# A change to a kernel

A Trainium2 kernel in raw Bass for eight cores. Each change is traced through the code before it is run; then its result is given, and at the end why.

## The inputs

From the reference program:

~~~python
kernel_name = 'mk_recurrent_d2_jaxref_r8_0ba7a1'
~~~

The reference program's inputs, by name, type and shape, before any split over the cores:

~~~text
L0_attn_x: float32 [4, 256, 512]
L0_attn_wq: float32 [512, 512]
L0_attn_wk: float32 [512, 512]
L0_attn_wv: float32 [512, 512]
L0_attn_wo: float32 [512, 512]
L0_ffn_gate_w: float32 [8, 512]
L0_ffn_gate_b: float32 [8]
L0_ffn_expert_w: float32 [8, 512, 512]
L0_ffn_expert_b: float32 [8, 512]
L1_attn_w_qkv: float32 [768, 512]
L1_attn_b_qkv: float32 [768]
L1_attn_w_dense: float32 [512, 512]
L1_attn_b_dense: float32 [512]
L1_ffn_router_w: float32 [4, 512]
L1_ffn_A: float32 [4, 16, 512]
L1_ffn_B: float32 [4, 512, 16]
~~~

## The kernel

This version passes the check below. Parts that the changes do not touch are left out, as marked.

~~~python
from collections import namedtuple
from contextlib import ExitStack
import numpy as np
import concourse.bass as bass
from concourse import mybir
from concourse.alu_op_type import AluOpType as ALU
F32 = mybir.dt.float32
F16 = mybir.dt.float16
BF16 = mybir.dt.bfloat16
U32 = mybir.dt.uint32
ACT = mybir.ActivationFunctionType
AX = mybir.AxisListType
CORES = 8
BATCH, SEQ, C = 4, 256, 512
P = 128
TILES = SEQ // P
CH = C // P
QT = (TILES, 1)
HEADS, HD = 32, 16
KV_HEADS = 8
GROUP = 4
PAIRS = GROUP // 2
GROUPS = HEADS // GROUP
BLK = 64
MAXROW = 3 * HD
FLAG = MAXROW + 2
BIG = 32768.0
VW = 2 * HD + 1
EXPERTS = 8
RANK, LORA = 16, 4
# ... lines 31 to 33 left out
STEPS = 3 * CH
FIRST = 5
WHOLE = 2
XS, WS = 16.0, 128.0
OUT = 1.0 / (XS * WS)
W_QKV0, W_QKV1 = 1536, 768
LATE = W_QKV0 // 512
UNITS = EXPERTS + 1
ROUTER_AT = EXPERTS
# ... lines 43 to 51 stand in the diff
    ctx = ExitStack()
    with ctx:
        def sb(name, shape, dt=F32):
            return ctx.enter_context(nc.sbuf_tensor(name, shape, dt))
        def ps(name, shape, dt=F32):
            return ctx.enter_context(nc.psum_tensor(name, shape, dt))
        w_all = sb("w_all", [P, EXPERTS, 2, CH, 512], F16)
# ... lines 59 to 64 stand in the diff
        slots = sb("slots", [P, SLOTS, SLOT])
        const = sb("const", [P, W_CONST])
# ... lines 67 to 73 stand in the diff
        upper = sb("upper", [P, P], F16)
        mask_qk = sb("mask_qk", [P, P], BF16)
        mask_kq = sb("mask_kq", [P, P], BF16)
        minus_half = sb("minus_half", [P, TILES])
        x0 = sb("x0", [P, TILES, C])
        xn = sb("xn", [P, TILES, C])
        ffn = sb("ffn", [P, TILES, C])
        th = xn
        result = ffn[:, 0, :]
        stats = sb("stats", [P, TILES, 6])
        mv = sb("mv", [P, TILES, 2])
# ... lines 85 to 92 stand in the diff
        ks0, ks1 = sb("ks0", [P, TILES, HEADS, BLK], F16), sb("ks1", [P, TILES, KV_HEADS, 2, BLK], F16)
        ks = [ks0[:], ks1[:].rearrange("p t h r k -> p t (h r) k")]
        y_split = ks0[:].rearrange("p t h k -> p (t h k)")[:, 0:2 * TILES * C].rearrange("p (i t n) -> p i t n", i=2, t=TILES)
        vs = [sb("vs0", [P, TILES, HEADS, VW], F16), sb("vs1", [P, TILES, KV_HEADS, VW], F16)]
# ... lines 97 to 101 left out
        p32 = sb("p32", [P, 4 * 512])
        rot, cosx = p32, p32[:, W_QKV1:2 * W_QKV1]
        p_his = sb("p_his", [P, 2, 3 * 512], F16)
        p_hi = [p_his[:, i, :] for i in range(2)]
        x32T = p_his[:].rearrange("p i n -> p (i n)").bitcast(F32)[:, 0:CH * SEQ].rearrange("p (c n) -> p c n", c=CH)
        p_lo = sb("p_lo", [P, 3 * 512], F16)
# ... lines 108 to 110 left out
        recip = sb("recip", [P, TILES, GROUP])
# ... lines 112 to 116 left out
        chosen = sb("chosen", [P, TILES, EXPERTS], F16)
# ... lines 118 to 132 left out
        mid = sb("mid", [P, LORA * RANK])
# ... lines 134 to 139 left out
        psO = ps("psO", [P, 512])
        tT = psT[:, :].bitcast(F16)
        o_ps = psO[:, 0:TILES * GROUP * (HD + 1)].rearrange("p (t h v) -> p t h v", t=TILES, h=GROUP)
        both = """x_in xn bn mv var rstd xt_ps xt_hi xt_lo proj small rope v_hi v_lo qk_hi qk_again qk_lo cleared logits top top_at top_f
# ... lines 144 to 153 stand in the diff
        def block_of(e):
            return (e + LATE) % EXPERTS
        def weight(name, dst, src, at, width):
            step = SLOT // width
# ... lines 158 to 163 left out
        for part in range(3):
# ... lines 165 to 168 left out
        for e in range(EXPERTS):
            weight(f"exp{e}", w_all[:, block_of(e)], a["w_exp"][e], 0, 512)
        weight("o0", w_o0, a["w_o0"], 0, C)
        weight("kv1", w_qkv1, a["w_kv1"], 512, 256)
        weight("q1", w_qkv1, a["w_q1"], 0, 512)
# ... lines 174 to 182 stand in the diff
            return dst, slot[:, 0:dst.shape[2]]
# ... lines 184 to 190 stand in the diff
            def until(self, up_to):
                lo, self.count = self.count, max(self.count, up_to)
                return range(lo, self.count)
        def heads(x, lo, hi):
            return x[:, lo:hi].rearrange("p (h d) -> p h d", d=HD)
        def stacks(l, t, part):
            if part == 1:
                return ks0[:, t] if l == 0 else ks1[:, t]
            return qs[0][:, t] if l == 0 else qs[1][:, 0, part // 2 * HEADS // 2:(part // 2 + 1) * HEADS // 2]
        def stacked(l, part, lo, hi):
            src = heads(rot, lo, hi)
            return src.unsqueeze(2).broadcast_to([P, KV_HEADS, 2, HD]) if l == 1 and part == 1 else src
# ... lines 203 to 205 left out
        def number0(t, part):
            return TILES * part + t
        def done(l, t):
            return t + 1 if l == 0 else TILES - t
        def maxima_before(n):
# ... lines 211 to 256 stand in the diff
        K_AT = PAIRS * SEQ
        def turned_queries(l):
            w = P * QT[l]
# ... lines 260 to 262 left out
        def queries(x, pair):
            return qT[x.group % 2][:, pair, :] if x.layer == 0 else qT1[:, x.group, pair, :]
        def keys(x, pair):
# ... lines 266 to 292 left out
        def chunked(x):
            return x is not None and x.group % 2 == 1
        @block.sync
# ... lines 296 to 314 stand in the diff
            pool.affine_select(out=mask_qk[:], in_=mask_qk[:], compare_op=ALU.is_ge, fill=NEG, base=0,
                               pattern=[[-1, P]], channel_multiplier=1).then_inc(s["masks"], 1)
            pool.affine_select(out=mask_kq[:], in_=mask_kq[:], compare_op=ALU.is_ge, fill=NEG, base=0,
                               pattern=[[1, P]], channel_multiplier=-1).then_inc(s["masks"], 1)
# ... lines 319 to 326 left out
            def clear_keys():
                pool.wait_ge(s["expert"], UNITS)
                pool.memset(w_all[:, LATE].rearrange("p a c n -> p (a c n)").bitcast(F32), 0.0).then_inc(s["off_diag"], 1)
            clear(0)
            pool.iota(iota, [[int(XS), SEQ]], base=0, channel_multiplier=0, allow_small_or_imprecise_dtypes=True)
            pool.memset(upper[:], XS).then_inc(s["upper"], 1)
# ... lines 333 to 345 stand in the diff
                        m = number0(t, part)
                        lo, hi = 512 * m, 512 * (m + 1)
                    else:
                        m, lo, hi = PROJ1[t, part]
                    pool.wait_ge(s[f"qk_hi{l}"], m + 1)
                    dst, src, low = stacks(l, t, part), stacked(l, part, lo, hi), (2 if part == 1 else 1) * HD
                    pool.tensor_tensor(dst[..., low:low + HD], src, dst[..., 0:HD], ALU.subtract).then_inc(s[f"qk_lo{l}"], 1)
            def low_parts(x):
                w = low_share(x)
# ... lines 355 to 360 stand in the diff
                pool.wait_ge(s["gather"], 2)
                pool.memset(ffn[:], 0.0).then_inc(s["ffn_in"], 1)
                for x in these:
                    low_parts(x)
                clear_keys()
            def run1(these):
# ... lines 367 to 381 stand in the diff
                    act.activation(dst[:, 0], src, ACT.Copy, scale=WS).then_inc(s["w_hi"], 1)
            def job(bank, kind, *at):
                ps = bank_of[bank]
                half = ps.bitcast(F16)
                if kind in ("weights", "high"):
                    split(*at)
                elif kind == "turn":
                    l, t = at
                    act.wait_ge(s[f"xt_ps{l}"], done(l, t))
                    if l == 0:
                        act.activation(x32T[:, :, t * P:(t + 1) * P], ps.rearrange("p (c n) -> p c n", c=CH),
                                       ACT.Copy, scale=XS * WS).then_inc(s["x_32"], 1)
                    act.activation(xT[:, 0, :, t * P:(t + 1) * P], ps.rearrange("p (c n) -> p c n", c=CH),
                                   ACT.Copy, scale=XS).then_inc(s[f"xt_hi{l}"], 1)
                elif kind == "proj":
# ... lines 397 to 405 left out
                    elif l == 0:
                        act.wait_ge(s["v_ps"], t + 1)
                        act.activation(vs[0][:, t, :, 0:HD], heads(ps, 0, 512), ACT.Copy, scale=OUT).then_inc(s["v_hi0"], 1)
                    elif part == 1:
                        act.wait_ge(s["proj1"], PROJ1[t, part][0] + 1)
                        act.activation(vs[1][:, t, :, 0:HD], heads(ps, 128, 256), ACT.Copy, scale=OUT).then_inc(s["v_hi1"], 1)
                elif kind == "stack":
                    l, t, part = at
                    if l == 0:
                        m = number0(t, part)
                        lo, hi = 512 * m, 512 * (m + 1)
                    else:
                        m, lo, hi = PROJ1[t, part]
# ... lines 419 to 429 stand in the diff
                        last = act.activation(xs[0][c][:], psBW[:, c // 2, SEQ * (c % 2):SEQ * (c % 2 + 1)], ACT.Copy)
                    last.then_inc(s["xs_hi"], 1)
                elif kind == "chosen":
                    act.wait_ge(s["chosen_T"], 1)
                    act.activation(permT[:], half[:, 0:TILES * SEQ].rearrange("p (t n) -> p t n", t=TILES), ACT.Copy, scale=XS * WS).then_inc(s["permT"], 1)
                    act.activation(chosenT[:], half[0:EXPERTS, TILES * SEQ:(TILES + 1) * SEQ], ACT.Copy, scale=XS).then_inc(s["chosenT"], 1)
                elif kind == "split_y":
                    t, = at
                    act.wait_ge(s["mixed"], UNITS - 1 + t)
                    act.activation(y_split[:, 0, t, :], ffn[:, t, :], ACT.Copy, scale=OUT).then_inc(s["y_hi"], 1)
# ... lines 440 to 461 left out
            def turned(x):
                act.wait_ge(s["t1"], x.n + 1)
                act.activation(qT[x.group % 2][:], turned_queries(x.layer), ACT.Copy)
                if x.n > 1:
                    act.wait_ge(s["st"], x.n - 1)
                dst, src = kT[x.group % 2], tT[:, K_AT:K_AT + PAIRS * SEQ].rearrange("p (j n) -> p j n", j=PAIRS)
                act.activation(dst[BLK:P, :, 1, :], src[BLK:P], ACT.Copy).then_inc(s["q_t"], 1)
# ... lines 469 to 471 left out
            def softmax(x, part):
                n, w = x.n, score_banks(x.layer)
                scale = HD ** -0.5 if x.layer == 0 else 1.0 / HD
                src = scores_place(x).rearrange("p a n -> p (a n)")
                if part == 0:
                    act.wait_ge(s["st"], n + 1)
                    if n > 1:
                        act.wait_ge(s["pv"], last_in_high_place(x))
                    act.activation(high_place(x), src, ACT.Exp, scale=scale).then_inc(s["p_hi"], 1)
                else:
                    if n:
                        act.wait_ge(s["p_lo"], last_in_place(x))
                    if last_in_place(x) > SHARED[0]:
                        act.wait_ge(s["p_lo_rest"], sum(m < last_in_place(x) for m in SHARED))
                    act.activation(exact_place(x), src, ACT.Exp, scale=scale).then_inc(s["p32"], 1)
            def chunk_hi(x):
                l, c = x.layer, x.group // 2
# ... lines 489 to 501 stand in the diff
                    if k + 2 < GROUPS:
                        turned(these[k + 2])
                    if k > 2 and k % 2 == 1:
# ... lines 505 to 516 stand in the diff
                for k in range(GROUPS + 1):
                    if k:
# ... lines 519 to 525 left out
                    for x in beside1.get(k, []) if k else []:
                        job(*x)
# ... lines 528 to 534 stand in the diff
                dve.wait_ge(s["const"], 16)
                dve.wait_ge(s[name], value)
            so_far = Pieces()
            def split(up_to):
                for i in so_far.until(up_to):
                    dst, src = piece(i)
                    dve.wait_ge(s["w_hi"], halves(i + 1))
                    dve.scalar_tensor_tensor(out=dst[:, 1], in0=src, scalar=WS, in1=dst[:, 0],
                                             op0=ALU.mult, op1=ALU.subtract).then_inc(s["w_lo"], 1)
# ... lines 544 to 551 left out
            def norm_x(l, t):
                dve.wait_ge(s[f"rstd{l}"], done(l, t))
                dve.tensor_scalar(xn[:, t, :], x0[:, t, :], mv[:, t, 0:1], rstd[:, t:t + 1],
                                  ALU.subtract, ALU.mult).then_inc(s[f"xn{l}"], 1)
# ... lines 556 to 610 left out
            def gates():
# ... lines 612 to 619 left out
                dve.tensor_scalar(r_gate[:], r_exp[:], r_rec[:, 0:1], LORA_SCALE * OUT * XS,
                                  ALU.mult, ALU.mult).then_inc(s["r_gate"], 1)
                dve.wait_ge(s["r_gate"], 1)
                dve.wait_ge(s["mid_raw"], 1)
                each = mid[:].rearrange("p (e r) -> p e r", e=LORA)
                dve.tensor_tensor(each, each, r_gate[:].unsqueeze(2).broadcast_to([P, LORA, RANK]), ALU.mult).then_inc(s["mid"], 1)
                dve.wait_ge(s["mid"], 1)
                dve.tensor_copy(mid16[:, 0, :], mid[:]).then_inc(s["mid_hi"], 1)
# ... lines 628 to 633 stand in the diff
                    dve.memset(ks[l][:, 1, :, FLAG], 0.0)
                    if l == 0:
                        dve.memset(qs[l][:, 0, :, FLAG], 0.0)
                    last_ = dve.memset(qs[l][:, QT[l] - 1, :, FLAG], BIG)
                last_.then_inc(s["flags"], 1)
            def job(bank, kind, *at):
# ... lines 640 to 647 stand in the diff
                    t, = at
                    norm_var(1, t, t + 1, done(1, t))
                elif kind == "norm1":
                    norm_x(1, *at)
                elif kind == "turn":
                    l, t = at
                    tok = slice(t * P, (t + 1) * P)
                    dve.wait_ge(s[f"xt_hi{l}"], done(l, t))
                    dve.scalar_tensor_tensor(out=xT[:, 1, :, tok], in0=ps.rearrange("p (c n) -> p c n", c=CH), scalar=XS,
                                             in1=xT[:, 0, :, tok], op0=ALU.mult, op1=ALU.subtract).then_inc(s[f"xt_lo{l}"], 1)
# ... lines 658 to 665 left out
                elif kind == "gather" and at[0] == 1:
                    dve.wait_ge(s["gather"], 2)
# ... lines 668 to 672 left out
                elif kind == "choose":
                    (choose, route)[at[0]]()
                elif kind == "split_y":
                    t, = at
# ... lines 677 to 682 stand in the diff
                    l, t, part = at
                    if l == 0 and part < 2:
                        m = number0(t, part)
                        dst = rot[:, 512 * m:512 * (m + 1)]
                        dve.wait_ge(s["rot"], number0(t, part) + 1)
                        dve.scalar_tensor_tensor(out=dst, in0=ps, scalar=rope0[:, t, 0:1], in1=dst,
                                                 op0=ALU.mult, op1=ALU.add).then_inc(s["rope0"], 1)
                    if l == 1:
                        n_h, half = KV_HEADS if part == 1 else HEADS // 2, HD // 2
                        w = HD * n_h
                        m, at_lo, at_hi = PROJ1[t, part]
                        dst = heads(rot, at_lo, at_hi)
# ... lines 695 to 697 left out
                        for lo in (0, half):
                            hi = half - lo
                            last_ = dve.tensor_tensor(dst[:, :, lo:lo + half], heads(ps, 0, w)[:, :, hi:hi + half],
# ... lines 701 to 739 left out
                    dve.tensor_tensor(x0[:, t, :], x0[:, t, :], ffn[:, t, :], ALU.add).then_inc(s["resid"], 1)
# ... lines 741 to 769 left out
                dve.tensor_copy(dst[0:BLK, :, 0, :], src[0:BLK]).then_inc(s["k_t"], 1)
# ... lines 771 to 780 left out
                    dve.tensor_reduce(out, src, AX.X, ALU.max, negate=True).then_inc(s["s_max"], 1)
            def outputs(x):
# ... lines 783 to 792 left out
                dst = attn[l][:, :, at:at + GROUP * HD].rearrange("p t (h d) -> p t h d", d=HD)
                dve.tensor_tensor(dst, o_ps[:, 0:w, :, 0:HD], recip[:, 0:w].unsqueeze(3).broadcast_to([P, w, GROUP, HD]),
                                  ALU.mult).then_inc(s[f"attn{l}"], 1)
            def low_rest(x):
                lo, hi = low_share(x), 512 * score_banks(x.layer)
                dve.wait_ge(s["p32"], x.n + 1)
                dve.wait_ge(s["pv"], last_low(x))
                dve.tensor_tensor(low_place(x)[:, lo:hi], exact_place(x)[:, lo:hi], high_place(x)[:, lo:hi],
                                  ALU.subtract).then_inc(s["p_lo_rest"], 1)
            def chunk_lo(x):
                l, c = x.layer, x.group // 2
                dve.wait_ge(s[f"at_hi{l}"], c + 1)
                dve.scalar_tensor_tensor(out=aT[l][:, 1, c, :], in0=turned_chunk(l), scalar=XS, in1=aT[l][:, 0, c, :],
                                         op0=ALU.mult, op1=ALU.subtract).then_inc(s[f"at_lo{l}"], 1)
            loaded = []
# ... lines 808 to 818 stand in the diff
                loaded.append(dve.value_load(first[0:1, 0:1], min_val=1, max_val=EXPERTS))
                for k in range(GROUPS):
# ... lines 821 to 829 left out
                    split(split_by[2 * k + 2])
                    job(0, "expert", k)
                    if k:
# ... lines 833 to 843 stand in the diff
                    if k + 1 < GROUPS:
                        maxima(these[k + 1])
# ... lines 846 to 852 left out
                    if k < GROUPS:
                        for x in beside1.get(k, []):
                            job(*x)
                outputs(these[GROUPS - 1])
# ... lines 857 to 884 stand in the diff
                at = slice(t * P, (t + 1) * P)
                steps = [(c, i, j) for c in range(CH) for i, j in ((0, 0), (0, 1), (1, 0))]
                for c, i, j in steps[slice(*part)]:
                    last_ = pe.matmul(out, lhs[:, i, c, at], w[:, j, c, lo:lo + out.shape[1]], start=start and (c, i, j) == steps[0],
                                      stop=(c, i, j) == steps[-1])
                return last_
            def whole_product(out, t):
                pe.wait_ge(s["x_32"], t + 1)
                at = slice(t * P, (t + 1) * P)
                for c in range(CH):
                    if c % 2 == 0:
                        pe.wait_ge(*staged(c // 2))
                    last_ = pe.matmul(out, x32T[:, c, at], piece(c // 2)[1][:, c % 2, :], start=c == 0, stop=c == CH - 1)
                return last_
            def unit_product(out, u):
# ... lines 900 to 902 left out
                for c, i, j in steps:
                    last_ = pe.matmul(out, xs[i][c][:, at], w[:, j, c, :], start=(c, i, j) == steps[0], stop=(c, i, j) == steps[-1])
# ... lines 905 to 916 left out
            def turn_qk(x):
                g, n = x.group, x.n
                if g == 0:
                    pe.wait_ge(s["qk_lo0"], 2 * TILES)
                    pe.wait_ge(s["qk_again0"], 2 * TILES)
                    pe.wait_ge(s["cleared0"], 1)
                    pe.wait_ge(s["flags"], 1)
                if n > 1:
                    pe.wait_ge(s["qm_t"], n - 1)
                turn_q(x)
                for t in range(TILES):
                    for j in range(PAIRS):
                        at, h = K_AT + j * SEQ + t * P, GROUP * g + 2 * j
                        last = pe.transpose(tT[:, at:at + P], ks0[:, t, h:h + 2, :].rearrange("p h k -> p (h k)"), ident16[:])
                last.then_inc(s["t1"], 1)
# ... lines 932 to 1054 left out
            def job(bank, kind, *at, lo=0, hi=STEPS):
# ... lines 1056 to 1058 left out
                half = ps.bitcast(F16)
# ... lines 1060 to 1066 left out
                if kind == "turn":
                    l, t = at
                    pe.wait_ge(s[f"xn{l}"], done(l, t))
                    for c in range(CH):
                        last_ = pe.transpose(ps[:, c * P:(c + 1) * P], xn[:, t, c * P:(c + 1) * P], ident32)
                    last_.then_inc(s[f"xt_ps{l}"], 1)
                elif kind == "small":
                    l, = at
                    pe.wait_ge(s["w_lo"], halves(until["small"]))
                    pe.wait_ge(s[f"xt_lo{l}"], TILES)
                    for i in range(QT[l]):
                        width = EXPERTS if l == 0 else W_SMALL - ROUTER_AT
                        last_ = product(ps[:, width * i:width * (i + 1)], xT, i + TILES - QT[l], w_small, (0, ROUTER_AT)[l])
                    last_.then_inc(s[f"small{l}"], 1)
                elif kind == "proj":
# ... lines 1082 to 1089 stand in the diff
                            last_.then_inc(s["v_ps"] if part == 2 else s["proj0"], 1)
                    else:
                        w, row, b_at, w_at = (256, B_KV, 0, 512) if part == 1 else (256, B_Q, 128 * part, 128 * part)
                        pe.wait_ge(s["w_lo"], halves(until["kv1" if part == 1 else "q1"]))
                        pe.wait_ge(s["xt_lo1"], done(1, t))
                        add_row(ps[:, 0:w], row, b_at)
                        product(ps[:, 0:w], xT, t, w_qkv1, w_at, start=False).then_inc(s["proj1"], 1)
                elif kind == "ranks":
                    pe.wait_ge(s["chosen"], 1)
# ... lines 1099 to 1106 left out
                    for k in range(TILES):
                        last_ = pe.matmul(ps[:, EXPERTS * TILES:EXPERTS * (TILES + 1)], ones[:], below[:, k, :], start=k == 0, stop=k == TILES - 1)
# ... lines 1109 to 1165 left out
                elif kind == "queries":
# ... lines 1167 to 1170 left out
                    for j in range(HEADS // 4):
                        h = HEADS // 2 * hf + 2 * j
                        last_ = pe.transpose(half[:, j * P:(j + 1) * P], qs[1][:, 0, h:h + 2, :].rearrange("p h k -> p (h k)"), ident16[:])
                    last_.then_inc(s["queries1"], 1)
                elif kind == "keys":
# ... lines 1176 to 1178 left out
                    for h in range(KV_HEADS // 2):
                        for t in range(TILES):
                            last_ = pe.transpose(half[:, h * SEQ + t * P:h * SEQ + (t + 1) * P],
                                                 ks1[:, t, KV_HEADS // 2 * hf + h].rearrange("p r k -> p (r k)"), ident16[:])
                    last_.then_inc(s["keys1"], 1)
                elif kind == "mid":
                    pe.wait_ge(s["mid_lo"], 1)
                    pe.wait_ge(s["p32"], TILES * GROUPS - 1)
                    pe.transpose(half[:, 0:P], mid16[:].rearrange("p a n -> p (a n)"), ident16[:]).then_inc(s["mid_ps"], 1)
                elif kind == "delta":
                    pe.wait_ge(s["w_lo"], halves(N))
                    pe.wait_ge(s["s_max"], maxima_before(TILES * GROUPS))
                    pe.wait_ge(s["midT"], 1)
                    for j in range(2):
                        last_ = pe.matmul(ps, midT[0:(P, P // 2)[j], :], w_b[0:(P, P // 2)[j], j, :], start=j == 0, stop=j == 1)
                    last_.then_inc(s["delta"], 1)
                elif kind == "out1":
                    pe.wait_ge(s["at_lo1"], hi // 3)
                    last_ = product(ps, aT[1], 0, w_o1, 0, start=False, part=(lo, hi))
                    if hi == STEPS:
# ... lines 1199 to 1212 stand in the diff
                    if k + 1 < GROUPS:
                        pe.wait_ge(s["k_t"], k + 2)
                    turn_q(these[k]).then_inc(s["t2"], 1)
                    if k + 1 < GROUPS:
                        scores(these[k + 1], 0, 2)
                    if k + 2 < GROUPS:
                        turn_qk(these[k + 2])
                    if k > 2 and k % 2 == 1:
                        turn_chunk(these[k - 2])
# ... lines 1222 to 1227 stand in the diff
                job(7, "expert", EXPERTS)
                values(these[GROUPS - 1])
                job(out0_bank(1), "out0", 1)
                turn_chunk(these[GROUPS - 1])
                job(y_bank(1), "y", 1)
            def run1(these):
                pe.wait_ge(s["at_lo0"], CH)
# ... lines 1235 to 1259 left out
                mid, delta = beside1[GROUPS]
# ... lines 1261 to 1267 left out
            def out1_bias(bank, _):
                pe.wait_ge(s["s_max"], maxima_before(TILES * GROUPS))
# ... lines 1270 to 1276 stand in the diff
    v = {k: np.asarray(w) for k, w in inputs.items()}
    rows = np.arange(W_QKV1).reshape(KV_HEADS, GROUP + 2, HD)
    order = np.concatenate([rows[:, :GROUP].ravel(), rows[:, GROUP].ravel(), rows[:, GROUP + 1].ravel()])
# ... lines 1280 to 1289 left out
    w_qkv1 = v["L1_attn_w_qkv"][order]
# ... lines 1291 to 1304 left out
    for core in range(CORES):
        b, half = divmod(core, TILES)
        tokens = np.arange(SEQ).reshape(TILES, P)[[1 - half, half]]
        t = tokens.astype(np.float32)[:, :, None]
        freq = (t * inv).astype(np.float32)
        tables = [np.concatenate([np.cos(t) * OUT, -np.sin(t) * OUT, np.sin(t) * OUT], axis=2),
# ... lines 1311 to 1317 stand in the diff
    nc = _bacc.Bacc("TRN2", target_bir_lowering=False, num_devices=1)
    aps = {name[3:]: nc.dram_tensor(name, x.shape, mybir.dt.from_np(x.dtype), kind="ExternalInput").ap() for name, x in in_maps[0].items()}
    aps["out"] = nc.dram_tensor("out", (P, C), F32, kind="ExternalOutput").ap()
# ... lines 1321 to 1323 left out
~~~

## The check

Each version is built for the chip and then run in the instruction-level simulator with its race detector on. The run must end, and the outputs must be finite and agree with the reference within bounds. A version can fail by a data race, a semaphore race, a deadlock, NaN or inf, wrong values, a read of memory that it has not written, or a refusal by the build. The simulator fills memory that was never written with NaN and refuses most reads of bytes that still belong to an earlier tile.

## Change 1, to the kernel above

~~~diff
--- before.py
+++ after.py
@@ -43,9 +43,9 @@
 A_AT = EXPERTS + LORA
 W_SMALL = A_AT + LORA * RANK
 SLOTS = 6
+EXTRA = 5
 SLOT = 1024
-ROPE0, COS1, SIN1, IOTA, SHUT, GATE_B, IDENT = 0, 6, 38, 70, 78, 79, 87
-W_CONST = IDENT + P
+ROPE0, COS1, SIN1, IOTA, SHUT, GATE_B, W_CONST = 0, 6, 38, 70, 78, 79, 87
 B_EXP, B_O, B_Q, B_KV = 0, 32, 64, 96
 Turn = namedtuple("Turn", "layer group n")
 def build(nc, a):
@@ -59,6 +59,7 @@
         w_o0 = sb("w_o0", [P, 2, CH, C], F16)
         w_qkv1 = sb("w_qkv1", [P, 2, CH, W_QKV1], F16)
         w_o1 = sb("w_o1", [P, 2, CH, C], F16)
+        w_o1_at = nc.sbuf_base - 2 * CH * C * 2
         w_small = sb("w_small", [P, 2, CH, W_SMALL], F16)
         w_b = sb("w_b", [P, 2, 512], F16)
         bias = sb("bias", [P, 2, 512], F16)
@@ -67,7 +68,8 @@
         rope0 = const[:, ROPE0:COS1].rearrange("p (t n) -> p t n", t=TILES)
         cos1 = const[:, COS1:SIN1].rearrange("p (t n) -> p t n", t=TILES)
         sin1 = const[:, SIN1:IOTA].rearrange("p (t n) -> p t n", t=TILES)
-        iota8, shut, gate_bias, ident32 = const[:, IOTA:SHUT], const[:, SHUT:GATE_B], const[:, GATE_B:IDENT], const[:, IDENT:W_CONST]
+        iota8, shut, gate_bias = const[:, IOTA:SHUT], const[:, SHUT:GATE_B], const[:, GATE_B:W_CONST]
+        ident32 = sb("ident32", [P, P])[:]
         ident16 = sb("ident16", [P, P], F16)
         identb = sb("identb", [P, P], BF16)
         ones = sb("ones", [P, P], F16)
@@ -85,8 +87,8 @@
         var_eps = sb("var_eps", [P, TILES])
         rstd = sb("rstd", [P, TILES])
         xT = sb("xT", [P, 2, CH, SEQ], F16)
-        xT_at = nc.sbuf_base - 2 * CH * SEQ * 2
-        xs = [[nc.alloc_sbuf_tensor_at(f"xs{i}{c}", [P, SEQ], F16, offset=xT_at + 2 * SEQ * (CH * i + c)) for c in range(CH)] for i in range(2)]
+        xs_at = w_o1_at + 2 * 3 * 512
+        xs = [[nc.alloc_sbuf_tensor_at(f"xs{i}{c}", [P, SEQ], F16, offset=xs_at + 2 * SEQ * (CH * i + c)) for c in range(CH)] for i in range(2)]
         x_nat = ffn[:].rearrange("p t n -> p (t n)").bitcast(F16).rearrange("p (i t n) -> p i t n", i=2, t=TILES)
         aT = [sb(f"aT{l}", [P, 2, CH, P * QT[l]], F16) for l in range(2)]
         qs = [sb(f"qs{l}", [P, QT[l], HEADS, BLK], F16) for l in range(2)]
@@ -144,10 +146,10 @@
             attn at_ps at_hi at_lo out th gated weighed"""
         one = """const x_32 x_out w_hi w_lo ones made masks rot cosx swap flags
             mid_raw chosen chosen_T chosenT permT ranks place slot_of early first perm upper nat_hi nat_lo gather xs_hi xs_lo sel twice apart mine ffn_in expert mixed y_hi y_lo y_ps resid
-            t1 q_t k_t s_ps s_max t2 qm_t st p32 p_hi p_lo p_lo_rest pv recip
+            t1 q_t k_t s_ps s_max t2 qm_t st p32 p_hi p_lo p_lo_rest pv recip ident
             r_bias r_exp r_first r_sel r_eg r_sum r_rec r_gate mid mid_hi mid_lo mid_ps midT delta v_ps final
             queries1 keys1 q_in k_in off_diag"""
-        names = one.split() + [n + l for n in both.split() for l in "01"] + [f"staged{i}" for i in range(SLOTS)]
+        names = one.split() + [n + l for n in both.split() for l in "01"] + [f"staged{i}" for i in range(SLOTS + EXTRA)]
         s = {n: ctx.enter_context(nc.semaphore("s_" + n)) for n in names}
         block = ctx.enter_context(nc.Block())
         pieces, until = [], {}
@@ -174,9 +176,19 @@
         weight("o1", w_o1, a["w_o1"], 0, C)
         small_weight("b", w_b[:], a["w_b"])
         N = len(pieces)
+        late = [w_o0[:].rearrange("p a c n -> p (a c n)").bitcast(F32), w_qkv1[:].rearrange("p a c n -> p (a c n)").bitcast(F32)]
+        def slot_no(i):
+            return i if i < SLOTS + EXTRA else (i - SLOTS - EXTRA) % SLOTS
+        def piece_ahead(i):
+            return i - SLOTS - EXTRA if i < 2 * SLOTS + EXTRA else i - SLOTS
+        def slot_at(n):
+            if n < SLOTS:
+                return slots[:, n, :]
+            half, n = (late[0], n - SLOTS) if n < SLOTS + 2 else (late[1], n - SLOTS - 2)
+            return half[:, SLOT * n:SLOT * (n + 1)]
         def piece(i):
             dst, src = pieces[i]
-            slot = slots[:, i % SLOTS, :]
+            slot = slot_at(slot_no(i))
             if len(dst.shape) == 4:
                 c, w = dst.shape[2:]
                 return dst, slot[:, 0:c * w].rearrange("p (c w) -> p c w", c=c)
@@ -184,7 +196,8 @@
         def halves(n):
             return n - WHOLE
         def staged(i):
-            return s[f"staged{i % SLOTS}"], 16 * (i // SLOTS + 1)
+            again = 0 if i < SLOTS + EXTRA else (i - SLOTS - EXTRA) // SLOTS + 1
+            return s[f"staged{slot_no(i)}"], 16 * (again + 1)
         split_by = [until["exp0"] + k for k in range(2 * GROUPS + 2)]
         class Pieces:
             count = WHOLE
@@ -211,46 +224,42 @@
             return 3 * min(n, GROUPS) + 2 * max(n - GROUPS, 0)
         def score_banks(l):
             return 3 if l == 0 else 2
-        W = [("weights", i) for i in range(N + 1)]
-        start = [("norm0", 0), ("norm0", 1), ("turn", 0, 0), ("turn", 0, 1), ("keep_warm", 3), ("flags",), ("natural",), W[4], ("proj", 0, 0, 0), W[5], ("proj", 0, 1, 0),
-                 ("stack", 0, 0, 0), W[6], ("small", 0), ("choose", 0), ("stack", 0, 1, 0), W[7], ("proj", 0, 0, 1), ("ranks",), W[8], ("proj", 0, 1, 1),
-                 ("stack", 0, 0, 1), W[9], ("proj", 0, 0, 2), ("stack", 0, 1, 1), ("proj", 0, 1, 2)]
-        lead = [("sel",), ("gather", 0), ("gather", 1)]
-        between = [("out0_rest", 1), ("gate", 1), ("out0", 0), ("y", 0), ("out0_rest", 0), ("weigh", 1), ("resid", 1), ("var", 1), ("gate", 0), ("weigh", 0), ("norm1", 1), ("resid", 0), ("var", 0),
-                   ("turn", 1, 1), ("keep_warm", 6), ("norm1", 0), ("high", until["o1"]), W[until["o1"] - 1], ("proj", 1, 1, 0), ("turn", 1, 0), ("stack", 1, 1, 0), ("proj", 1, 1, 1), ("high", N),
-                   ("proj", 1, 0, 1), ("stack", 1, 1, 1), ("stack", 1, 0, 1), ("queries", 0),
-                   ("proj", 1, 1, 2), ("keys", 0), ("small", 1), ("stack", 1, 1, 2), ("choose", 1)]
-        beside1 = {0: [(6, "keys", 1), (0, "queries", 1)], GROUPS - 2: [(0, "gates"), (0, "weights", until["o1"])], GROUPS - 1: [(0, "weights", N)], GROUPS: [(3, "mid"), (1, "delta")]}
+        start_pe = [("turn", 0, 0), ("turn", 0, 1), ("keep_warm", 2), ("proj", 0, 0, 0), ("proj", 0, 1, 0), ("small", 0), ("proj", 0, 0, 1), ("ranks",), ("proj", 0, 1, 1),
+                    ("proj", 0, 0, 2)]
+        start_act = [("turn", 0, 0), ("turn", 0, 1), ("weights", 4), ("proj", 0, 0, 0), ("weights", 5), ("proj", 0, 1, 0), ("weights", 7), ("proj", 0, 0, 1),
+                     ("stack", 0, 0, 0), ("stack", 0, 1, 0), ("proj", 0, 1, 1), ("stack", 0, 0, 1), ("stack", 0, 1, 1), ("proj", 0, 0, 2), ("weights", 8)]
+        start_dve = [("turn", 0, 0), ("flags",), ("turn", 0, 1), ("natural",), ("weights", 4), ("proj", 0, 0, 0), ("weights", 5), ("proj", 0, 1, 0), ("small", 0), ("choose", 0),
+                     ("weights", 7), ("proj", 0, 0, 1), ("ranks",), ("again", 0, 0), ("again", 1, 0), ("proj", 0, 1, 1), ("again", 0, 1), ("again", 1, 1), ("proj", 0, 0, 2), ("weights", 8)]
+        start_pool = [("natural",), ("stack", 0, 0, 0), ("stack", 0, 1, 0), ("stack", 0, 0, 1), ("stack", 0, 1, 1)]
+        between_pe = [("out0_rest", 1), ("y", 0), ("out0", 0), ("out0_rest", 0), ("turn", 1, 1), ("keep_warm", 4), ("proj", 1, 1, 0), ("turn", 1, 0), ("proj", 1, 1, 1),
+                      ("proj", 1, 0, 1), ("queries", 0), ("proj", 1, 1, 2), ("keys", 0), ("small", 1)]
+        between_act = [("gate", 1), ("gate", 0), ("turn", 1, 1), ("high", until["o1"] - 1), ("turn", 1, 0), ("stack", 1, 1, 0), ("proj", 1, 1, 1), ("proj", 1, 0, 1),
+                       ("stack", 1, 1, 1), ("stack", 1, 0, 1), ("queries", 0), ("proj", 1, 1, 2), ("keys", 0), ("stack", 1, 1, 2), ("high", N)]
+        between_dve = [("gate", 1), ("weigh", 1), ("resid", 1), ("var", 1), ("norm1", 1), ("gate", 0), ("weigh", 0), ("turn", 1, 1), ("resid", 0), ("var", 0), ("norm1", 0),
+                       ("proj", 1, 1, 0), ("turn", 1, 0), ("proj", 1, 1, 1), ("proj", 1, 0, 1), ("proj", 1, 1, 2), ("keys", 0), ("small", 1)]
+        between_pool = [("var", 1), ("var", 0), ("stack", 1, 1, 0), ("stack", 1, 1, 1), ("stack", 1, 0, 1), ("stack", 1, 1, 2)]
+        beside1 = {0: [(6, "keys", 1), (0, "queries", 1)], 2: [(0, "choose", 1)], GROUPS - 2: [(0, "gates"), (0, "weights", until["o1"])], GROUPS - 1: [(0, "weights", N)],
+                   GROUPS: [(3, "mid"), (1, "delta")]}
         end = [(2, "out1"), (2, "add")]
         bank_of = [psW, psS[:, 0, :], psS[:, 1, :], psB[:, 0, :], psB[:, 1, :], psB[:, 2, :], psO[:], psT[:]]
-        OFF_PE = ("high", "norm0", "flags", "natural", "norm1", "weigh", "var", "gate", "gates", "add", "weights", "stack", "resid", "choose", "split_y")
+        OFF_PE = ("gates", "add", "weights", "choose", "split_y")
         def on_pe(x):
             return x[0] not in OFF_PE
         def out0_bank(t):
             return (2, 1)[t]
         def y_bank(t):
             return (4, 3)[t]
-        def banked(jobs, order):
-            out, i = [], 0
-            for x in jobs:
-                if x[0] in ("out0", "out0_rest"):
-                    out.append((out0_bank(x[1]), *x))
-                    continue
-                if x[0] in ("y", "gate"):
-                    out.append((y_bank(x[1]), *x))
-                    continue
-                if x[0] == "gather":
-                    out.append(((3, 5)[x[1]], *x))
-                    continue
-                out.append((order[i % len(order)], *x))
-                i += on_pe(x)
-            return out
-        def program(job, run0, run1):
-            for x in banked(start, (0, 1, 6, 2, 4, 3, 5, 1, 6, 0, 2)):
-                job(*x)
+        START_BANK = {("turn", 0, 0): 0, ("turn", 0, 1): 1, ("proj", 0, 0, 0): 2, ("proj", 0, 1, 0): 4, ("small", 0): 3, ("proj", 0, 0, 1): 5, ("proj", 0, 1, 1): 6,
+                      ("ranks",): 2, ("proj", 0, 0, 2): 1, ("keep_warm", 2): 6}
+        BETWEEN_BANK = {("turn", 1, 1): 5, ("keep_warm", 4): 0, ("proj", 1, 1, 0): 6, ("turn", 1, 0): 0, ("proj", 1, 1, 1): 1, ("proj", 1, 0, 1): 2, ("queries", 0): 5,
+                        ("proj", 1, 1, 2): 6, ("keys", 0): 0, ("small", 1): 5, ("out0", 0): 2, ("out0", 1): 1, ("out0_rest", 0): 2, ("out0_rest", 1): 1,
+                        ("y", 0): 4, ("y", 1): 3, ("gate", 0): 4, ("gate", 1): 3}
+        def program(job, start, run0, between, run1):
+            for x in start:
+                job(START_BANK.get(x, 0), *x)
             run0(turns(0))
-            for x in banked(between, (5, 0, 6, 0, 1, 2, 5, 6, 0, 5)):
-                job(*x)
+            for x in between:
+                job(BETWEEN_BANK.get(x, 0), *x)
             run1(turns(1))
             for x in end:
                 job(*x)
@@ -296,19 +305,28 @@
         def _(sp):
             for t in range(TILES):
                 sp.dma_start(x0[:, t, :], a["x"][:, t, :]).then_inc(s[f"x_in{t}"], 16)
-            sp.dma_start(const[:], a["const"]).then_inc(s["const"], 16)
             for i in range(N):
-                if SLOTS <= i < SLOTS + WHOLE:
-                    sp.wait_ge(s["proj0"], TILES)
-                elif i >= SLOTS:
-                    sp.wait_ge(s["w_lo"], halves(i - SLOTS + 1))
+                if i == WHOLE:
+                    sp.dma_start(const[:], a["const"]).then_inc(s["const"], 16)
+                if i >= SLOTS + EXTRA:
+                    if piece_ahead(i) < WHOLE:
+                        sp.wait_ge(s["proj0"], TILES)
+                    else:
+                        sp.wait_ge(s["w_lo"], halves(piece_ahead(i) + 1))
                 sp.dma_start(piece(i)[1], pieces[i][1]).then_inc(staged(i)[0], 16)
             sp.wait_ge(s["final"], 1)
             sp.dma_start(a["out"], result).then_inc(s["x_out"], 16)
             sp.wait_ge(s["x_out"], 16)
         @block.gpsimd
         def _(pool):
+            pool.memset(ident32, 1.0).then_inc(s["ident"], 1)
             pool.memset(minus_half[:], -0.5).then_inc(s["masks"], 1)
+            pool.wait_ge(s["ident"], 1)
+            pool.affine_select(out=ident32, in_=ident32, compare_op=ALU.is_ge, fill=0.0, base=0,
+                               pattern=[[-1, P]], channel_multiplier=1).then_inc(s["ident"], 1)
+            pool.wait_ge(s["ident"], 2)
+            pool.affine_select(out=ident32, in_=ident32, compare_op=ALU.is_ge, fill=0.0, base=0,
+                               pattern=[[1, P]], channel_multiplier=-1).then_inc(s["ident"], 1)
             pool.memset(mask_qk[:], 0.0).then_inc(s["masks"], 1)
             pool.memset(mask_kq[:], 0.0).then_inc(s["masks"], 1)
             pool.wait_ge(s["masks"], 3)
@@ -333,13 +351,15 @@
             pool.wait_ge(s["upper"], 1)
             pool.affine_select(out=upper[:], in_=upper[:], compare_op=ALU.is_gt, fill=0.0, base=0,
                                pattern=[[1, P]], channel_multiplier=-1).then_inc(s["upper"], 1)
-            def rms(l, lo, hi, count):
-                pool.wait_ge(s[f"var{l}"], count)
-                pool.tensor_tensor(rstd[:, lo:hi], var_eps[:, lo:hi], minus_half[:, lo:hi], ALU.pow).then_inc(s[f"rstd{l}"], 1)
+            def rms(l, t):
+                pool.wait_ge(s[f"var{l}"], done(l, t))
+                pool.tensor_tensor(rstd[:, t:t + 1], var_eps[:, t:t + 1], minus_half[:, t:t + 1], ALU.pow).then_inc(s[f"rstd{l}"], 1)
             def job(_, kind, *at):
                 if kind == "var":
-                    t, = at
-                    rms(1, t, t + 1, done(1, t))
+                    rms(1, *at)
+                elif kind == "natural":
+                    pool.wait_ge(s["xn0"], TILES)
+                    pool.tensor_scalar(x_nat[:, 0], xn[:], XS, None, ALU.mult).then_inc(s["nat_hi"], 1)
                 elif kind == "stack":
                     l, t, part = at
                     if l == 0:
@@ -355,6 +375,8 @@
                 pool.wait_ge(s["p32"], x.n + 1)
                 if last_low(x):
                     pool.wait_ge(s["pv"], last_low(x))
+                else:
+                    pool.wait_ge(s["chosen_T"], 1)
                 pool.tensor_tensor(low_place(x)[:, 0:w], exact_place(x)[:, 0:w], high_place(x)[:, 0:w],
                                    ALU.subtract).then_inc(s["p_lo"], 1)
             def run0(these):
@@ -367,15 +389,17 @@
                 for x in these:
                     low_parts(x)
             for t in range(TILES):
-                rms(0, t, t + 1, t + 1)
+                rms(0, t)
             clear(1)
-            program(job, run0, run1)
+            program(job, start_pool, run0, between_pool, run1)
         @block.scalar
         def _(act):
             so_far = Pieces()
             def split(up_to):
                 for i in so_far.until(up_to):
                     act.wait_ge(*staged(i))
+                    if i == until[f"exp{EXPERTS - 1}"]:
+                        act.wait_ge(s["w_lo"], halves(SLOTS + EXTRA))
                     if i == until[f"exp{EXPERTS - LATE - 1}"]:
                         act.wait_ge(s["v_ps"], TILES)
                     dst, src = piece(i)
@@ -419,11 +443,9 @@
                     dst = stacks(l, t, part)
                     act.wait_ge(s[f"rope{l}"], m + 1)
                     act.activation(dst[..., 0:HD], stacked(l, part, lo, hi), ACT.Copy).then_inc(s[f"qk_hi{l}"], 1)
-                    j = 1 if part == 1 else 2
-                    act.activation(dst[..., j * HD:(j + 1) * HD], stacked(l, part, lo, hi), ACT.Copy).then_inc(s[f"qk_again{l}"], 1)
-                elif kind == "natural":
-                    act.wait_ge(s["xn0"], TILES)
-                    act.activation(x_nat[:, 0], xn[:], ACT.Copy, scale=XS).then_inc(s["nat_hi"], 1)
+                    if l == 1:
+                        j = 1 if part == 1 else 2
+                        act.activation(dst[..., j * HD:(j + 1) * HD], stacked(l, part, lo, hi), ACT.Copy).then_inc(s["qk_again1"], 1)
                 elif kind == "gather" and at[0] == 0:
                     act.wait_ge(s["gather"], 1)
                     for c in range(CH):
@@ -489,13 +511,12 @@
                 act.wait_ge(s[f"at_ps{l}"], c + 1)
                 act.activation(aT[l][:, 0, c, :], turned_chunk(l), ACT.Copy, scale=XS).then_inc(s[f"at_hi{l}"], 1)
             def run0(these):
+                job(3, "gather", 0)
                 turned(these[0])
-                for x in banked(lead, (2,)):
-                    job(*x)
+                split(split_by[0] - 1)
+                turned(these[1])
+                job(6, "proj", 0, 1, 2)
                 split(split_by[0])
-                turned(these[1])
-                job(6, "chosen")
-                split(split_by[1])
                 for k in range(GROUPS):
                     with_maxima(these[k])
                     split(split_by[2 * k + 2])
@@ -505,12 +526,13 @@
                         chunk_hi(these[k - 2])
                     softmax(these[k], 0)
                     softmax(these[k], 1)
+                    if k == 0:
+                        job(6, "chosen")
                     split(split_by[2 * k + 3])
                 job(0, "split_y", 0)
-                split(until["kv1"])
+                split(until["q1"])
                 job(0, "split_y", 1)
                 chunk_hi(these[GROUPS - 1])
-                split(until["q1"])
             def run1(these):
                 for x in beside1[0]:
                     job(*x)
@@ -528,7 +550,7 @@
                 chunk_hi(these[GROUPS - 1])
             act.wait_ge(s["masks"], 1)
             act.activation(r_bias[:], minus_half[:, 0:1], ACT.Exp)
-            program(job, run0, run1)
+            program(job, start_act, run0, between_act, run1)
         @block.vector
         def _(dve):
             def wait_alone(name, value):
@@ -628,6 +650,7 @@
                 dve.wait_ge(s["mid_hi"], 1)
                 dve.tensor_tensor(mid16[:, 1, :], mid[:], mid16[:, 0, :], ALU.subtract).then_inc(s["mid_lo"], 1)
             def flags():
+                dve.wait_ge(s["const"], 16)
                 for l in range(2):
                     n_k = (HEADS, 2 * KV_HEADS)[l]
                     dve.tensor_copy(ks[l][:, 0, :, FLAG], shut.broadcast_to([P, n_k]))
@@ -640,8 +663,6 @@
                 ps = bank_of[bank]
                 if kind == "weights":
                     split(*at)
-                elif kind == "norm0":
-                    norm_x(0, *at)
                 elif kind == "flags":
                     flags()
                 elif kind == "var":
@@ -677,6 +698,12 @@
                     dve.wait_ge(s["y_hi"], t + 1)
                     dve.scalar_tensor_tensor(out=y_split[:, 1, t, :], in0=ffn[:, t, :], scalar=OUT, in1=y_split[:, 0, t, :],
                                              op0=ALU.mult, op1=ALU.subtract).then_inc(s["y_lo"], 1)
+                elif kind == "again":
+                    t, part = at
+                    m = number0(t, part)
+                    dst, j = stacks(0, t, part), 1 if part == 1 else 2
+                    dve.wait_ge(s["qk_hi0"], m + 1)
+                    dve.tensor_copy(dst[..., j * HD:(j + 1) * HD], dst[..., 0:HD]).then_inc(s["qk_again0"], 1)
                 elif kind == "gates":
                     gates()
                 elif kind == "proj":
@@ -808,11 +835,12 @@
             def in_second(u):
                 return (EXPERTS - loaded[0] + u) & EXPERTS
             def run0(these):
+                job(2, "sel")
+                job(5, "gather", 1)
                 k_turned(these[0])
-                for x in banked(lead, (2,)):
-                    job(*x)
                 maxima(these[0], 0, 2)
                 k_turned(these[1])
+                job(6, "proj", 0, 1, 2)
                 maxima(these[0], 2, 3)
                 split(split_by[0])
                 dve.wait_ge(s["first"], 1)
@@ -833,11 +861,12 @@
                         outputs(these[k - 1])
                 low_rest(these[GROUPS - 1])
                 job(0, "split_y", 0)
+                split(until["q1"] - 1)
                 job(7, "expert", EXPERTS)
                 job(0, "split_y", 1)
                 outputs(these[GROUPS - 1])
+                split(until["q1"])
                 chunk_lo(these[GROUPS - 1])
-                split(until["q1"] - 1)
             def run1(these):
                 maxima(these[0])
                 for k in range(GROUPS + 1):
@@ -857,28 +886,29 @@
                 for x in beside1[GROUPS]:
                     job(*x)
                 chunk_lo(these[GROUPS - 1])
+            dve.memset(ones[:], XS).then_inc(s["ones"], 1)
             for i in range(2):
                 dve.memset(kT[i][BLK:P, :, 0, :], 0.0)
                 dve.memset(kT[i][0:BLK, :, 1, :], 0.0)
             for l in range(2):
                 dve.memset(vs[l][:, :, :, HD:HD + 1], 1.0)
             dve.memset(logits[1][:, :, LORA:8], NEG)
-            dve.memset(ones[:], XS).then_inc(s["ones"], 1)
+            dve.wait_ge(s["ident"], 3)
+            dve.tensor_copy(ident16[:], ident32)
+            dve.tensor_copy(identb[:], ident32).then_inc(s["made"], 1)
             for t in range(TILES):
                 dve.wait_ge(s[f"x_in{t}"], 16)
                 norm_stats(0, t)
                 norm_var(0, t, t + 1, t + 1)
-            dve.wait_ge(s["const"], 16)
-            dve.tensor_copy(ident16[:], ident32)
-            dve.tensor_copy(identb[:], ident32).then_inc(s["made"], 1)
-            program(job, run0, run1)
+                norm_x(0, t)
+            program(job, start_dve, run0, between_dve, run1)
         @block.tensor
         def _(pe):
             def keep_warm(out, n):
                 for _ in range(n):
                     pe.matmul(out, ones[:], ones[:].unsqueeze(1).broadcast_to([P, GROUP, P]), start=True, stop=True)
             pe.wait_ge(s["ones"], 1)
-            keep_warm(psO[:], 12)
+            keep_warm(psO[:], 10)
             pe.wait_ge(s["made"], 1)
             pe.wait_ge(s["masks"], 5)
             def product(out, lhs, t, w, lo, start=True, part=(0, STEPS)):
@@ -1082,8 +1112,12 @@
                     l, t, part = at
                     if l == 0:
                         if part:
-                            pe.wait_ge(s["w_lo"], halves(until[f"qkv0_{part}"]))
-                            last_ = product(ps, xT, t, w_all[:, part], 0, part=(lo, hi))
+                            for at_lo, at_hi, late_ in ((0, STEPS // 2, 1), (STEPS // 2, STEPS, 0)):
+                                if lo <= at_lo and at_hi <= hi:
+                                    pe.wait_ge(s["w_lo"], halves(until[f"qkv0_{part}"] - late_))
+                                    if part == 1:
+                                        pe.wait_ge(s["xt_lo0"], t + 1)
+                                    last_ = product(ps, xT, t, w_all[:, part], 0, part=(at_lo, at_hi))
                         else:
                             last_ = whole_product(ps, t)
                         if hi == STEPS:
@@ -1199,14 +1233,16 @@
                         last_.then_inc(s["out1"], 1)
             loaded = []
             def run0(these):
-                turn_qk(these[0])
-                for x in banked(lead, (2,)):
-                    job(*x)
+                job(2, "sel")
+                job(3, "gather", 0)
+                job(5, "gather", 1)
                 pe.wait_ge(s["first"], 1)
                 loaded.append(pe.value_load(first[0:1, 0:1], min_val=1, max_val=EXPERTS))
+                turn_qk(these[0])
+                job(6, "proj", 0, 1, 2, hi=STEPS // 2)
                 scores(these[0], 0, 2)
                 turn_qk(these[1])
-                job(6, "chosen")
+                job(6, "proj", 0, 1, 2, lo=STEPS // 2)
                 scores(these[0], 2, 3)
                 for k in range(GROUPS):
                     pe.wait_ge(s["s_max"], maxima_before(k + 1))
@@ -1222,6 +1258,8 @@
                     scores_t(these[k])
                     if k + 1 < GROUPS:
                         scores(these[k + 1], 2, 3)
+                    if k == 0:
+                        job(6, "chosen")
                     job(0, "expert", k)
                     if k:
                         values(these[k - 1])
@@ -1270,7 +1308,7 @@
                 add_row(bank_of[bank], B_O)
             def job_or_rest(bank, kind, *at):
                 job(bank, kind, *at, lo=STEPS - 3 if kind == "out1" else 0)
-            program(job_or_rest, run0, run1)
+            program(job_or_rest, start_pe, run0, between_pe, run1)
 def kernel(**inputs):
     import concourse.bacc as _bacc
     from concourse.bass_utils import run_bass_kernel_spmd as _run
@@ -1311,7 +1349,7 @@
                   np.concatenate([np.cos(freq), np.cos(freq)], axis=2) * OUT,
                   np.concatenate([-np.sin(freq), np.sin(freq)], axis=2) * OUT]
         tables = [w.transpose(1, 0, 2).reshape(P, -1) for w in tables]
-        tables += [np.tile(np.arange(8), (P, 1)), np.full((P, 1), 0.0 if half else -BIG), np.tile(v["L0_ffn_gate_b"], (P, 1)), np.eye(P)]
+        tables += [np.tile(np.arange(8), (P, 1)), np.full((P, 1), 0.0 if half else -BIG), np.tile(v["L0_ffn_gate_b"], (P, 1))]
         in_maps.append({"x": v["L0_attn_x"][b][tokens].transpose(1, 0, 2),
                         "const": np.concatenate([w.astype(np.float32) for w in tables], axis=1), **shared})
     in_maps = [{"in_" + name: np.ascontiguousarray(x) for name, x in m.items()} for m in in_maps]
~~~

### Trace

**Step 1. Hunks.**
- Constants: `EXTRA = 5`; the identity leaves `const`.
- `w_o1_at`; `ident32` as its own tensor; `xs` moves from `xT` into `w_o1`.
- Semaphores: `ident`, 11 `staged`.
- `slot_no`, `piece_ahead`, `slot_at`: five staging slots in `w_o0` and `w_qkv1`.
- Job lists per engine, with bank tables in place of `banked`.
- SP: `const` is loaded after two pieces, with new reuse waits.
- Pool: builds the identity, takes `natural`, waits on `chosen_T`.
- ACT: a wait before `o0`; the layer-0 second copy goes; `chosen` follows `softmax(these[0])`.
- DVE: `again`, `const` waited in `flags`, `norm_x` in the preamble, `run0` reordered.
- PE: part products in two halves, `proj(0,1,2)` in `run0`.
- Host: `np.eye` dropped.

**Step 2. Extra slots.** `w_o0` is 2·4·512·2 = 8192 bytes, or 2048 F32, two slots. `w_qkv1` is 12288 bytes, or 3072 F32, three slots. `slot_at(6)` and `(7)` give 0 and 1 of the first; `slot_at(8..10)` give 0..2 of the second. All are in bounds.

Reuse: i=11 gives slot 0, ahead 0, so `proj0 >= 2`, count 32. i=13 waits for piece 2. i=16 takes slot 5 with ahead 5. i=17 has slot 0, ahead 11, count 48. Each count matches the number of loads into that slot.

Can ACT write `w_o0` and `w_qkv1` over pieces 6..10? At the first `o0` piece it waits `halves(11)` = 9, so pieces 2..10 have had both halves made, and `w_lo` follows `w_hi`. `kv1` and `q1` come later on the same queue. Closed.

**Step 3. `xs` inside `w_o1`.** The base lies 8192 bytes below `sbuf_base` straight after `w_o1`. `xs` runs from 3072 to 3072 + 8·512 = 7168, inside 8192. The `o1` split writes there first in `("high", until["o1"] - 1)`, after ACT's `("turn", 1, 1)` waits `xt_ps1`. That increment is on a transpose issued after every `expert` product. The Trainium skill, on TensorE, says matmuls start and complete in program order, so the `xs` reads are over. DVE's low half of `o1` follows `w_hi`. What sits in the first 3072 bytes is in left-out lines.

**Step 4. Identity.** The memset gives 1; the first select keeps p−j ≥ 0, the second j−p ≥ 0; the diagonal stays. The waits are 1, 2, then DVE's 3. PE uses `ident32` only after `made`, which comes after that. The skill warns that Pool instructions do not order its cores against each other; the explicit waits cover this.

**Step 5. Start, deadlock question.** ACT and DVE run `weights` 4, 5, 7, then `proj(0,0,2)`, then 8. PE's second half needs `halves(until["qkv0_2"])`. If `until["qkv0_2"]` were 8, ACT and DVE would wait for a product that waits for their split. The lines that order part 1, `small`, part 2 and the bias are left out. Part 1 at 2..3, `small` at 4, part 2 at 5..6 would suit all the lists. No cycle is shown.

**Step 6. Start, banks.** `turn(0,0)` 0, `turn(0,1)` 1, products 2 and 4, `small` 3, then 5, `ranks` 2, `proj(0,1,1)` 6, `proj(0,0,2)` 1. Bank 2 for `ranks`: PE waits `chosen`, which DVE raises after its rope read of bank 2. Bank 1 for `proj(0,0,2)`: `small` waited `xt_lo0 >= 2`. Bank 6 held only warm-up output. All three are ordered.

**Step 7. `again`.** Its order is m=0,1,2,3, matching ACT's stack order, and it waits `qk_hi0 >= m+1`. Part 0 writes columns 32..47 and part 1 writes 16..31; Pool's low part takes the other 16. PE still waits `qk_again0 >= 4`. Closed.

**Step 8. `run0` and bank 6.** The first half runs channels 0,1 with `start`; the second runs 2,3 with `stop` and the increment. DVE reaches `proj(0,1,2)` after `k_turned(these[1])`, which PE feeds first. `chosen` then reuses bank 6: PE has waited `s_max >= 3`, and DVE issues that third maximum after its own `proj(0,1,2)` job.

Next, `values(these[0])` writes `psO`, bank 6, at k=1. ACT reads `chosen` there after `softmax(these[0])`, so `p32 >= 1` no longer covers that read. However, PE's `turn_qk(these[3])` precedes it and waits `qm_t >= 2`. If ACT's `with_maxima(these[1])` raises that, as the call order suggests, it follows ACT's `chosen`; the increment itself is left out.

Pool's new `chosen_T` wait: PE's `chosen` needs `scores_t(these[0])` and `scores(these[1], …)`, none of which waits on `p_lo`. No cycle appears.

**Step 9. `const`.** DVE once waited for `const` before all jobs, so every engine inherited it. DVE now waits in `flags`, before its first `rope0` read in `proj`.

ACT's layer-0 `proj` raises `rot`. It inherits `proj0`, hence `x_32`, `xn0` and `staged(0..1)`; none comes after DVE's `flags`. If ACT takes its sine scale from `rope0`, that read needs an order behind the `const` load, for example a `const` wait of its own. ACT's lines 397 to 405 are left out, so neither the read nor a wait is shown. The question stays open and is the largest doubt.

**Step 10. Remaining places.** Pool `natural`: F32 SBUF to F16 SBUF, [P,2,512] on both sides, legal for GpSimd; it waits `xn0 >= 2`, and DVE waits for `nat_hi`. In `between`, PE's `turn(1,1)` needs DVE `norm1(1)`, which now comes before DVE `gate(0)`; ACT's `gate(0)` needs `y(0)`, issued earlier on PE. `xn` doubles as `th` per tile, and `norm1(t)` follows `weigh(t)`. `choose 1` in `beside1[2]` is kept off PE by `OFF_PE`. SP's piece 31 would wait for piece 25's low half, made in `run0`. Total space does not grow.

**Step 11. Weighing.** No printed line shows a fault. The riskiest printed access is `xs` over `w_o1`, closed by ACT's wait on `xt_ps1`. The doubts are ACT's read of `const` (a data race if unguarded) and the piece order (a deadlock). A pass is the likelier forecast, held with moderate confidence.

Verdict before the run: it passes the check (chance of passing: 62 in 100).

### Result

The version failed with a data race.

~~~text
RaceCondition: Single-core race (core 0)
READ(w_o1) without proper synchronization with prior op WRITE(w_o1) which is DVE instruction #235, but this READ is only synchronized with DVE instructions through #227.
Prior Instruction I-1113 : DVE TensorScalarPtr wait:S[s_w_hi]>=28 out=[dt.float16@w_o1_set+2048:[[4096, 128], [1, 1024]]] in=[dt.float32@slots_set:[[6144, 128], [1, 1024]], 128, dt.float16@w_o1_set:[[4096, 128], [1, 1024]]] op0=AluOpType.mult reverse0=False op1=AluOpType.subtract reverse1=False apply_transpose=False is_tensor_scalar_addr=False is_scalar_tensor_tensor=True is_tensor_tensor_scan=False negate_second_output=False  update:S[s_w_lo]++1
Current Instruction I-2879 :  PE Matmult out=[dt.float32@psS_set+512:[[1024, 128], [1, 512]]] in=[dt.float16@w_o1_set+2048:[[4096, 128], [1, 512]], dt.float16@aT1_set:[[1024, 128], [1, 128]]] start_tensor_calc=False stop_tensor_calc=False tile_size=(128, 128) tile_position=(0, 0) 
~~~

## Trying a fix

The reader is PE's `out1` product: `aT1` against `w_o1` element 2048, which is the low half of channel 0, into `psS` bank 1. The writer is DVE #235, which makes that half; PE is ordered only through DVE #227. `w_hi>=28` gives piece 29, the first of `o1`. The printed `out1` job waits for `at_lo1`, not for `w_lo`. The old `between` held `W[until["o1"] - 1]`, so DVE made piece 29's low half before layer 1. The new `between_dve` drops it, leaving it to `beside1[GROUPS - 2]`. A repair must put the split back before DVE's `turn(1,0)`: PE's `proj(1,0,1)` waits `xt_lo1 >= 2`, which orders it. A PE wait in `out1` could deadlock, since the early parts are issued in left-out lines, likely before DVE's late split.

~~~diff
--- before.py
+++ after.py
@@ -237,5 +237,5 @@
                        ("stack", 1, 1, 1), ("stack", 1, 0, 1), ("queries", 0), ("proj", 1, 1, 2), ("keys", 0), ("stack", 1, 1, 2), ("high", N)]
         between_dve = [("gate", 1), ("weigh", 1), ("resid", 1), ("var", 1), ("norm1", 1), ("gate", 0), ("weigh", 0), ("turn", 1, 1), ("resid", 0), ("var", 0), ("norm1", 0),
-                       ("proj", 1, 1, 0), ("turn", 1, 0), ("proj", 1, 1, 1), ("proj", 1, 0, 1), ("proj", 1, 1, 2), ("keys", 0), ("small", 1)]
+                       ("weights", until["o1"] - 1), ("proj", 1, 1, 0), ("turn", 1, 0), ("proj", 1, 1, 1), ("proj", 1, 0, 1), ("proj", 1, 1, 2), ("keys", 0), ("small", 1)]
         between_pool = [("var", 1), ("var", 0), ("stack", 1, 1, 0), ("stack", 1, 1, 1), ("stack", 1, 0, 1), ("stack", 1, 1, 2)]
         beside1 = {0: [(6, "keys", 1), (0, "queries", 1)], 2: [(0, "choose", 1)], GROUPS - 2: [(0, "gates"), (0, "weights", until["o1"])], GROUPS - 1: [(0, "weights", N)],
~~~

DVE makes piece 29's low half before `turn(1,0)`, and PE inherits it through `xt_lo1 >= 2`. ACT supplies the high half in `("high", until["o1"] - 1)`, after `turn(1,1)` and before its own `turn(1,0)`, so no cycle appears and the old `xs` reads are over. `Pieces` keeps the later split from repeating it, and no space or count changes. The second piece keeps its old place. What remains is a second fault near the end that this race hid. Chance of passing: 87 in 100.

The patched version passed the check.

The run confirms that the added job orders the read; the patched version was not run on a chip. It cures the fault and restores one lost job, giving up DVE's later split of piece 29. "before layer 1" is loose to the point of error: the old job follows `("turn", 1, 1)`. "A repair must put the split back before DVE's `turn(1,0)`" is too strict: any order that puts the low half before PE's read would do. "could deadlock" guesses at left-out lines and is unproven, so a `w_lo` wait in PE's `out1` may be another repair.

## Why change 1 failed

The code and the message give the rule: PE may read the low half of `w_o1` only behind an order that covers DVE's write of it. `at_lo1` shows that the attention chunk is ready and says nothing of a later split. The Trainium skill's overview says engines run in parallel and synchronize only through semaphores, so on a chip PE could multiply stale bytes, here old `xs` data.

The trace in hindsight. Step 3 stopped short at "DVE's low half of `o1` follows `w_hi`". That sentence is true, but the step checked the writer against ACT and never asked which wait carries that write to PE's `out1`. Its claim that the `("high", until["o1"] - 1)` job writes over `xs` first is false: that job fills the high half of piece 29, bytes 0 to 2047, below `xs`, while the low half, bytes 4096 to 6143, lies inside it. Step 1 had reduced the rewritten lists to "Job lists per engine", so the lost DVE job was not recorded. Step 10 looked at `beside1` only for `choose`.

The printed code was enough to make this the main doubt, although the `run1` lines that place PE's `out1` parts are left out. `between_act` has a `high` job for `o1` and `between_dve` has no counterpart. PE's printed `out1` has no `w_lo` wait, unlike `proj`, `small` and `delta`, and its `lo`, `hi` arguments show that it runs in parts.

Step 11 therefore passed over the printed `between_dve` line that the patch mends, and its forecast of a pass was wrong. The doubts in steps 5 and 9, piece order and ACT's `const` read, are in the patched version unchanged and drew no report there.

To carry over. When a shared job list is split per engine, list each job an engine loses and find the consumers of its result; a consumer with no wait of its own on that result may have relied on the old position, so look for another order that still covers it.
